# A change to a kernel

A Trainium2 kernel in raw Bass. Each change is traced through the code before it is run; then its result is given, and at the end why.

## The inputs

The reference program's inputs, by name, type and shape:

~~~text
x: float32 [4096, 512]
adj: float32 [4096, 4096]
L0_gnn_weight: float32 [512, 512]
L0_gnn_linear_i: float32 [1, 8, 64]
L0_gnn_linear_j: float32 [1, 8, 64]
L1_gnn_Wks: float32 [8, 512, 64]
L1_gnn_Wqs: float32 [8, 512, 64]
L1_gnn_Wvs: float32 [8, 512, 64]
L1_gnn_Wo: float32 [8, 64, 512]
~~~

## The kernel

This version passes the check below. Parts that the changes do not touch are left out, as marked.

~~~python
import math
from contextlib import ExitStack
import numpy as np
import concourse.bass as bass
from concourse import mybir
F32 = mybir.dt.float32
BF16 = mybir.dt.bfloat16
I32 = mybir.dt.int32
U16 = mybir.dt.uint16
F16 = mybir.dt.float16
F8 = mybir.dt.float8e4
U32 = mybir.dt.uint32
# ... lines 13 to 15 left out
ds = bass.ds
P = 128
N = 4096
D = 512
H = 8
F = D // H
KB = D // P
NT = N // P
CW = 512
C = N // CW
TC = CW // P
U = C * H
PIECES = N // CW
VG = 2 * F + 2
VA = 2 * F + 1
BIG = 2.0 ** 56
STEEP = 2.0 ** 60
VSCALE = 4096.0
PSHIFT = 8.0 * 25 * math.log(2.0)
# ... lines 35 to 40 stand in the diff
class Chain:
    def __init__(self, eng, sem):
        self.eng, self.sem, self.base, self.n = eng, sem, 0, 0
    def at(self, base):
        self.base, self.n = base, 0
    def __call__(self, ins):
        self.n += 1
        ins.then_inc(self.sem, 1)
        self.eng.wait_ge(self.sem, self.base + self.n)
def gate(eng, passed):
    eng.sem_inc(passed, 1)
class Space:
    def __init__(self, nc, ctx, tag):
        self.nc, self.ctx, self.tag = nc, ctx, tag
    def sb(self, name, shape, dt):
        return self.ctx.enter_context(self.nc.sbuf_tensor(f"{self.tag}_{name}", shape, dt))
    def ps(self, name, shape, dt):
        return self.ctx.enter_context(self.nc.psum_tensor(f"{self.tag}_{name}", shape, dt))
    def sem(self, name):
        return self.ctx.enter_context(self.nc.semaphore(f"{self.tag}_{name}"))
def make_constants(nc, k):
    with ExitStack() as ctx:
        s = Space(nc, ctx, "c")
        made = s.sem("made")
        block = ctx.enter_context(nc.Block())
        @block.gpsimd
        def _(pool):
            nc.gpsimd.memset(k.identf[:], 0.0).then_inc(made, 1)
            pool.wait_ge(made, 1)
            nc.gpsimd.affine_select(out=k.identf[:], in_=k.identf[:], compare_op=ALU.not_equal, fill=1.0, base=0,
                                    pattern=[[-1, P]], channel_multiplier=1).then_inc(made, 1)
        @block.vector
        def _(dve):
            dve.wait_ge(made, 2)
            hi = float(np.float16(8 * IDENTITY_BIAS))
            nc.vector.tensor_copy(k.identb[:], k.identf[:])
            nc.vector.tensor_copy(k.identh[:], k.identf[:])
            nc.vector.tensor_scalar(k.bias_hi[:], k.identf[:], hi, None, ALU.mult)
            nc.vector.tensor_scalar(k.bias_lo[:], k.identf[:], 8 * IDENTITY_BIAS - hi, None, ALU.mult)
            nc.vector.tensor_scalar(k.offdiag[:], k.identf[:], -1.0, 1.0, ALU.mult, ALU.add)
            nc.vector.tensor_scalar(k.edgediag[:], k.identf[:], EDGE, None, ALU.mult)
            nc.vector.memset(k.ones[:], 1.0)
            nc.vector.memset(k.minus_big[:], -BIG)
def project_gat(nc, k, x, weight, linear_i, linear_j, scr):
    with ExitStack() as ctx:
# ... lines 86 to 88 left out
        wl = s.sb("wl", [P, D], F32)
        w2 = s.sb("w2", [P, KB, 2 * H], F32)
        xs = s.sb("xs", [P, 2, TC, D], F32)
        xT = s.sb("xT", [P, 2, KB, CW], F32)
        wh = s.sb("wh", [P, NT, D], F32)
# ... lines 94 to 97 left out
        turned = s.ps("turned", [P, 2, D], F32)
# ... lines 99 to 102 left out
        folded, chain = s.sem("folded"), s.sem("chain")
        t_done, t_copied = s.sem("t_done"), s.sem("t_copied")
# ... lines 105 to 107 left out
        block = ctx.enter_context(nc.Block())
        x_c = x.rearrange("(n p) d -> p n d", p=P)
        @block.sync
        def _(sp):
            sp.dma_start(w[:], weight.rearrange("(k p) n -> p k n", p=P)).then_inc(loaded_w, 16)
            for n, lin_dram in enumerate((linear_i, linear_j)):
                sp.dma_start(lin[:, n, :], lin_dram.rearrange("a h f -> (a h f)").partition_broadcast(P)).then_inc(loaded_w, 16)
            sp.dma_start(xs[:, 0], x_c[:, 0:TC, :]).then_inc(loaded_x[0], 16)
            sp.dma_start(xs[:, 1], x_c[:, TC:2 * TC, :]).then_inc(loaded_x[1], 16)
            with sp.Fori(0, C // 2 - 1) as i:
                for b in range(2):
                    sp.wait_ge(t_done, TC * (2 * i + b + 1))
                    sp.dma_start(xs[:, b], x_c[:, ds((2 * i + b + 2) * TC, TC), :]).then_inc(loaded_x[b], 16)
            sp.wait_ge(aT_copied, C + 1)
            sp.dma_start(scr.a_i[:, :], aT[0:H, :]).then_inc(stored, 16)
            sp.wait_ge(topped, 2)
            sp.dma_start(scr.top_a[:, :], topT[:]).then_inc(stored, 16)
            sp.dma_start(scr.top_wh[:, :], top[:]).then_inc(stored, 16)
            sp.wait_ge(stored, 48)
# ... lines 127 to 188 left out
        def _(act):
            act.sem_inc(wh_copied, 3)
            with act.Fori(0, C // 2) as i:
                for b in range(2):
                    for t in range(TC):
                        n = TC * (2 * i + b) + t
                        act.wait_ge(wh_done, n + 1)
                        nc.scalar.copy(wh[:, ds(n, 1), :].rearrange("p a d -> p (a d)"), ps_wh[:, t % 2, :]).then_inc(wh_copied, 1)
                        nc.scalar.copy(aij[:, ds(n, 1), :].rearrange("p a d -> p (a d)"), ps_a[:, t % 2, 0:2 * H]).then_inc(wh_copied, 1)
            act.wait_ge(wh_copied, 2 * NT + 3)
            act.dma_start(scr.wh[:, :, :], wh[:]).then_inc(wh_stored, 16)
            act.wait_ge(wh_stored, 16)
def build_tables(nc, k, adj, scr):
    with ExitStack() as ctx:
        s = Space(nc, ctx, "b")
        tops = s.sb("tops", [P, P + 2 * H], F32)
        shift = s.sb("shift", [P, NT, H], F32)
# ... lines 206 to 212 left out
        wh = s.sb("wh", [P, 4, D], F32)
        prod = s.sb("prod", [P, 4, D], F32)
        tab = s.sb("tab", [P, 2, H, 2, VG], F16)
        loaded, chain, exped = s.sem("loaded"), s.sem("chain"), s.sem("exped")
        ready = s.sem("ready")
        ld = [s.sem(f"ld{i}") for i in range(2)]
        mult, high, low, stored = s.sem("mult"), s.sem("high"), s.sem("low"), [s.sem("stored0"), s.sem("stored1")]
        passed = s.sem("passed")
# ... lines 221 to 224 left out
        turned = s.ps("turned", [P, 2, TC, CW], BF16)
        adj_in = [s.sem(f"adj_in{i}") for i in range(4)]
        cast, masked, t_done, copied = (s.sem(n) for n in ("cast", "masked", "t_done", "copied"))
        row_out = [s.sem("row_out0"), s.sem("row_out1")]
        col_out = [s.sem("col_out0"), s.sem("col_out1")]
        block = ctx.enter_context(nc.Block())
# ... lines 231 to 283 left out
        def _(dve):
# ... lines 285 to 306 left out
            for i in range(0, NT // 2):
# ... lines 308 to 314 left out
                for b in range(2):
                    t = 2 * i + b
                    dve.wait_ge(ld[b], 16 * (i + 1))
                    for z in range(2):
                        nc.vector.tensor_tensor(prod[:, 2 * b + z, :].rearrange("p (h f) -> p h f", f=F),
                                                wh[:, b, :].rearrange("p (h f) -> p h f", f=F),
                                                vg[:, z, ds(t, 1), :].rearrange("p a h -> p h a").to_broadcast([P, H, F]),
                                                ALU.mult).then_inc(mult, 1)
                    for z in range(2):
                        dve.wait_ge(high, 2 * t + z + 1)
                        nc.vector.tensor_tensor(tab[:, b, :, z, F + 1:2 * F + 1], prod[:, 2 * b + z, :].rearrange("p (h f) -> p h f", f=F),
                                                tab[:, b, :, z, 0:F], ALU.subtract).then_inc(low, 1)
        @block.scalar
        def _(act):
            act.sem_inc(col_out[0], 16)
            act.sem_inc(col_out[1], 16)
            act.sem_inc(stored[0], 16)
            act.sem_inc(stored[1], 16)
            act.wait_ge(chain, 4)
            nc.scalar.activation(vf[:, 0], shift[:], ACT.Exp).then_inc(exped, 1)
            nc.scalar.activation(vf[:, 1], shift[:], ACT.Exp, scale=SLOPE).then_inc(exped, 1)
            act.wait_ge(chain, 9)
# ... lines 337 to 339 left out
            for i in range(0, NT // 2):
                for b in range(4):
                    g = 4 * i + b
                    act.wait_ge(t_done, g + 1 + 2)
                    act.wait_ge(col_out[b % 2], 16 * (2 * i + b // 2 + 1))
                    nc.scalar.copy(colm[:, b % 2], turned[:, b % 2], saturate=False).then_inc(copied, 1)
                for b in range(2):
                    t = 2 * i + b
                    act.wait_ge(stored[b], 16 * (i + 1))
                    for z in range(2):
                        nc.scalar.copy(tab[:, b, :, z, F:F + 1], vh[:, z, ds(t, 1), :].rearrange("p a h -> p h a"))
                        nc.scalar.copy(tab[:, b, :, z, 2 * F + 1:VG], vl[:, z, ds(t, 1), :].rearrange("p a h -> p h a"))
                        act.wait_ge(mult, 2 * t + z + 1)
                        nc.scalar.copy(tab[:, b, :, z, 0:F], prod[:, 2 * b + z, :].rearrange("p (h f) -> p h f", f=F)).then_inc(high, 1)
        @block.tensor
        def _(pe):
            pe.sem_inc(copied, 2)
            for i in range(0, G // 4):
                for b in range(4):
                    g = 4 * i + b
                    pe.wait_ge(cast, g + 1)
                    pe.wait_ge(copied, g + 1)
                    for jt in range(TC):
                        for it in range(TC):
# ... lines 364 to 370 stand in the diff
    with ExitStack() as ctx:
        s = Space(nc, ctx, "g")
        strip = s.sb("strip", [P, 2, NT, CW], F8)
        vals = s.sb("vals", [P, 2, NT, 2 * VG], F16)
        arow = s.sb("arow", [P, 2, CW], F32)
        step = s.sb("step", [P, RING, 4, CW], F8)
        pos = s.sb("pos", [P, RING, 4, CW], F8)
# ... lines 378 to 404 stand in the diff
            def load_half(h, b, half):
                tiles = slice(half * NT // 2, (half + 1) * NT // 2)
                sp.dma_start(vals[:, b, tiles], scr.gat_v[h, :, tiles, :]).then_inc(vals_in[half][b], 16)
# ... lines 408 to 417 left out
            for g in range(PIECES // 2, PIECES):
                load_piece(0, g)
# ... lines 420 to 426 stand in the diff
                    sp.wait_ge(neg_made, QUADS * u)
                    gate(sp, passed)
                    for g in range(PIECES):
                        load_piece(c + 1, g)
                if u + 2 < U:
                    sp.wait_ge(multiplied, QUADS * u + QUADS // 2)
                    load_half((h + 2) % H, b, 0)
                    sp.wait_ge(act_stepped, QUADS * (u + 1))
                    sp.wait_ge(own_stepped, QUADS * (u + 1))
# ... lines 436 to 444 stand in the diff
                u, j = n // QUADS, n % QUADS
                h, b = u % H, u % 2
                if j == 0:
                    act.wait_ge(rows_in[b], 16 * (u // 2 + 1))
                if n >= RING:
                    act.wait_ge(pos_made, n - RING + 1)
                for t in range(4):
                    if t != OWN:
                        ins = nc.scalar.activation(step[:, n % RING, t, :], arow[:, b, :], ACT.Sigmoid, scale=STEEP,
                                                   bias=k.steep[:, h, 4 * j + t:4 * j + t + 1], saturate=False)
                ins.then_inc(act_stepped, 1)
        @block.vector
        def _(dve):
# ... lines 458 to 460 left out
            def own_step(n):
# ... lines 462 to 467 left out
                nc.vector.tensor_scalar(step[:, n % RING, OWN, :], arow[:, b, :], k.a_j[:, 4 * j + OWN, h:h + 1], 0.0,
                                        ALU.add, ALU.is_gt, saturate=False).then_inc(own_stepped, 1)
            def positive(n):
# ... lines 471 to 476 left out
                if n >= RING:
                    dve.wait_ge(multiplied, n - RING + 1)
# ... lines 479 to 486 left out
            def evacuate(u):
                c, h, b = u // H, u % H, u % 2
                dve.wait_ge(multiplied, QUADS * (u + 1))
                nc.vector.tensor_tensor(scaled[:], acc[:, b, :, 0:2 * VG].rearrange("p q (z v) -> p q z v", z=2),
                                        k.row_factors[:, c * TC:(c + 1) * TC, h, :].unsqueeze(3).to_broadcast([P, TC, 2, VG]),
# ... lines 492 to 530 stand in the diff
                positive(n)
                if n + 1 < U * QUADS:
                    own_step(n + 1)
# ... lines 534 to 557 stand in the diff
                u, j = n // QUADS, n % QUADS
                b = u % 2
                if j == 0 and u >= 2:
                    pe.wait_ge(evac, u - 1)
                if j % (QUADS // 2) == 0:
                    pe.wait_ge(vals_in[j // (QUADS // 2)][b], 16 * (u // 2 + 1))
                pe.wait_ge(neg_made, n + 1)
                for t in range(4):
                    for it in range(TC):
                        rows = slice(it * P, (it + 1) * P)
                        for edges, lo, hi in ((pos, 0, VG), (neg, VG, 2 * VG)):
                            mm = pe.matmul(acc[:, b, it, lo:hi], edges[:, n % RING, t, rows], vals[:, b, 4 * j + t, lo:hi],
                                           start=j == 0 and t == 0 and lo == 0, stop=j == QUADS - 1 and t == 3, skip_group_check=True)
                mm.then_inc(multiplied, 1)
# ... lines 572 to 737 stand in the diff
    ROWS_B = F + 1
    VW = VA + F + 1
    EARLY = 28
    assert TILES == STEPS
    with ExitStack() as ctx:
        s = Space(nc, ctx, "m")
        kA = s.sb("kA", [P, KSLOTS, N], F16)
        kB = s.sb("kB", [P, SLOTS, N], F16)
        qA = s.sb("qA", [P, SLOTS, CW], F16)
        qB = s.sb("qB", [P, SLOTS, CW], F16)
        qC = s.sb("qC", [P, KSLOTS, CW], F16)
        v = s.sb("v", [P, SLOTS, NT, VA], F16)
        strip = s.sb("strip", [P, NT, CW], F8)
        rows = s.sb("rows", [P, TC, N], BF16)
# ... lines 752 to 758 left out
        num = s.sb("num", [P, TC, F], F32)
        den = s.sb("den", [P, TC, 1], F32)
        rden = s.sb("rden", [P, TC, 1], F32)
# ... lines 762 to 769 left out
        ones_in, strip_fixed, rows_fixed = s.sem("ones_in"), s.sem("strip_fixed"), s.sem("rows_fixed")
# ... lines 771 to 774 left out
        scored, exped, split, multiplied = s.sem("scored"), s.sem("exped"), s.sem("split"), s.sem("multiplied")
        copied, got_used, chain, o_ready = s.sem("copied"), s.sem("got_used"), s.sem("chain"), s.sem("o_ready")
        o_out, passed, passed_p, passed_v = (s.sem(n) for n in ("o_out", "passed", "passed_p", "passed_v"))
        block = ctx.enter_context(nc.Block())
# ... lines 779 to 782 left out
        def _(sp):
# ... lines 784 to 787 left out
            def load_keys(u):
                at, hf, tile, h = place(u)
# ... lines 790 to 1019 left out
            def divide(u):
                dve.wait_ge(got_used, u + 2)
                nc.vector.reciprocal(rden[:], den[:]).then_inc(inverted, 1)
                dve.wait_ge(inverted, u + 1)
                dve.wait_ge(o_out, 16 * (u + 1))
                nc.vector.tensor_tensor(o[:], num[:], rden[:].to_broadcast([P, TC, F]), ALU.mult).then_inc(o_ready, 1)
# ... lines 1026 to 1051 left out
def finish(nc, k, Wo, scr, out):
    with ExitStack() as ctx:
# ... lines 1054 to 1056 left out
        xs = s.sb("xs", [P, 2, TC, D], F32)
# ... lines 1058 to 1060 left out
        bn = s.sb("bn", [P, TC, 6], F32)
        mv = s.sb("mv", [P, TC, 2], F32)
        root = s.sb("root", [P, TC], F32)
        rstd = s.sb("rstd", [P, TC], F32)
        tmp = s.sb("tmp", [P, TC], F32)
        turned = s.ps("turned", [P, 2, D], F32)
        ps_y = s.ps("ps_y", [P, 2, D], F32)
        w_in, c_in = s.sem("w_in"), [s.sem("c_in0"), s.sem("c_in1")]
        t_done, t_copied, y_done, y_added = s.sem("t_done"), s.sem("t_copied"), s.sem("y_done"), s.sem("y_added")
        chain, var_ready, rooted, normed = s.sem("chain"), s.sem("var_ready"), s.sem("rooted"), s.sem("normed")
        z_out, passed, passed_v = [s.sem("z_out0"), s.sem("z_out1")], s.sem("passed"), s.sem("passed_v")
        block = ctx.enter_context(nc.Block())
        o_v = scr.o.rearrange("(n p) d -> p n d", p=P)
        x1_v = scr.x1.rearrange("(n p) d -> p n d", p=P)
# ... lines 1075 to 1077 left out
            def load(c, b):
                sp.dma_start(os_[:, b], o_v[:, ds(c * TC, TC), :]).then_inc(c_in[b], 16)
                sp.dma_start(xs[:, b], x1_v[:, ds(c * TC, TC), :]).then_inc(c_in[b], 16)
# ... lines 1081 to 1122 left out
        def _(dve):
# ... lines 1124 to 1127 left out
            with dve.Fori(0, C // 2) as i:
                for b in range(2):
# ... lines 1130 to 1132 left out
                    for t in range(TC):
# ... lines 1134 to 1137 left out
                        ins = nc.vector.bn_stats(bn[:, t, :], y[:, b, t, :])
                    link(ins)
                    gate(dve, passed_v)
                    for t in range(TC):
                        ins = nc.vector.bn_aggr(mv[:, t, :], bn[:, t, :])
# ... lines 1143 to 1151 left out
                    for t in range(TC):
                        ins = nc.vector.tensor_scalar(z[:, b, t, :], y[:, b, t, :], mv[:, t, 0:1], rstd[:, t:t + 1],
                                                      ALU.subtract, ALU.mult)
                    ins.then_inc(normed, 1)
        @block.scalar
        def _(act):
            def turn(c, t):
                act.wait_ge(t_done, TC * c + t + 1)
                nc.scalar.copy(oT[:, t % 2], turned[:, t % 2, :].rearrange("p (k n) -> p k n", k=KB)).then_inc(t_copied, 1)
            def take_root(c):
                act.wait_ge(var_ready, c + 1)
                nc.scalar.activation(root[:], tmp[:], ACT.Sqrt).then_inc(rooted, 1)
            for t in range(TC):
                turn(0, t)
            with act.Fori(1, C) as c:
                turn(c, 0)
                take_root(c - 1)
                for t in range(1, TC):
                    turn(c, t)
            take_root(C - 1)
class Kept:
    pass
def build(nc, x, adj, weight, linear_i, linear_j, Wks, Wqs, Wvs, Wo, out):
    k, scr = Kept(), Kept()
    with ExitStack() as ctx:
# ... lines 1177 to 1179 left out
        k.identf = s.sb("identf", [P, P], F32)
        k.identb = s.sb("identb", [P, P], BF16)
        k.identh = s.sb("identh", [P, P], F16)
        k.bias_hi = s.sb("bias_hi", [P, P], F16)
        k.bias_lo = s.sb("bias_lo", [P, P], F16)
        k.offdiag = s.sb("offdiag", [P, P], BF16)
        k.ones = s.sb("ones", [P, P], F32)
        k.mean_wh = s.sb("mean_wh", [P, D], F32)
        k.a_i = s.sb("a_i", [P, NT, H], F32)
        k.a_j = s.sb("a_j", [P, NT, H], F32)
        k.steep = s.sb("steep", [P, H, NT], F32)
        k.minus_big = s.sb("minus_big", [P, 1], F32)
# ... lines 1192 to 1198 stand in the diff
        scr.wh = dram("wh", (P, NT, D), F32)
        scr.gat_v = dram("gat_v", (H, P, NT, 2 * VG), F16)
        scr.row_mask = dram("row_mask", (N, N), BF16)
        scr.edge_T = dram("edge_T", (N, N), F8)
        scr.y = dram("y", (N, D), F32)
        scr.x1 = dram("x1", (N, D), F32)
        scr.q_hi = dram("q_hi", (D, N), F16)
        scr.q_lo = dram("q_lo", (D, N), F16)
        scr.k_hi = dram("k_hi", (D, 2 * N), F16)
        scr.k_lo = dram("k_lo", (D, 2 * N), F16)
        scr.v = dram("v", (H, P, 2 * NT, VA), F16)
        scr.offset = dram("offset", (U, CW), F16)
        scr.o = dram("o", (N, D), F32)
# ... lines 1212 to 1219 stand in the diff
def kernel(**inputs):
    import concourse.bacc as _bacc
    from concourse.bass_utils import run_bass_kernel_spmd as _run
# ... lines 1223 to 1228 left out
    args.append(nc.dram_tensor("out_0", (N, D), F32, kind="ExternalOutput").ap())
    build(nc, *args)
    return _run(nc, [arrays], core_ids=[0]).results[0]["out_0"]
~~~

## The check

Each version is built for the chip and then run in the instruction-level simulator with its race detector on. The run must end, and the outputs must be finite and agree with the reference within bounds. A version can fail by a data race, a semaphore race, a deadlock, NaN or inf, wrong values, a read of memory that it has not written, or a refusal by the build. The simulator fills memory that was never written with NaN and refuses most reads of bytes that still belong to an earlier tile.

## Change 1, to the kernel above

~~~diff
--- before.py
+++ after.py
@@ -35,6 +35,7 @@
 HALVE = 2.0 ** -5
 UPPER = 2.0 ** 16
 EDGE = 2.0 ** -6
+WSCALE = 2.0 ** 6
 SLOPE = 0.2
 EPS = 1e-5
 IDENTITY_BIAS = 0.01
@@ -364,7 +365,7 @@
                             mm = pe.transpose(turned[:, b % 2, jt, it * P:(it + 1) * P],
                                               none[:, b % 2, it, jt * P:(jt + 1) * P], k.identb[:])
                     mm.then_inc(t_done, 1)
-def gat(nc, k, x, scr):
+def gat(nc, k, scr):
     QUADS = NT // 4
     RING = 4
     OWN = 3
@@ -378,27 +379,17 @@
         neg = s.sb("neg", [P, RING, 4, CW], F8)
         scaled = s.sb("scaled", [P, TC, 2, VG], F32)
         part = s.sb("part", [P, TC, 2, F + 1], F32)
-        num = s.sb("num", [P, TC, H, F], F32)
-        den = s.sb("den", [P, TC, H], F32)
-        lone = s.sb("lone", [P, TC, H], F32)
-        rden = s.sb("rden", [P, TC, H], F32)
-        xs = s.sb("xs", [P, TC, D], F32)
-        y = s.sb("y", [P, TC, D], F32)
-        y2 = s.sb("y2", [P, TC, D], F32)
-        bn = s.sb("bn", [P, TC, 6], F32)
-        mv = s.sb("mv", [P, TC, 2], F32)
+        num = s.sb("num", [P, 2, TC, H, F], F32)
         acc = s.ps("acc", [P, 2, TC, 512], F32)
         vals_in = [[s.sem(f"vals_in{half}{b}") for b in range(2)] for half in range(2)]
         rows_in = [s.sem("rows_in0"), s.sem("rows_in1")]
         strip_in = [[s.sem(f"strip_in{b}{g}") for g in range(PIECES // 4)] for b in range(2)]
-        x_in, multiplied = s.sem("x_in"), s.sem("multiplied")
+        multiplied = s.sem("multiplied")
         act_stepped, own_stepped, pos_made, neg_made = (s.sem(n) for n in ("act_stepped", "own_stepped", "pos_made", "neg_made"))
-        chain, evac, den_ready = s.sem("chain"), s.sem("evac"), s.sem("den_ready")
-        y_ready, y_normed, y_out, x_used = s.sem("y_ready"), s.sem("y_normed"), s.sem("y_out"), s.sem("x_used")
-        passed, passed_v = s.sem("passed"), s.sem("passed_v")
+        chain, evac, num_ready, passed = (s.sem(n) for n in ("chain", "evac", "num_ready", "passed"))
+        num_out = [s.sem("num_out0"), s.sem("num_out1")]
         block = ctx.enter_context(nc.Block())
         strip_v = scr.edge_T.rearrange("(g t p) i -> p g t i", p=P, g=PIECES)
-        x_v = x.rearrange("(n p) d -> p n d", p=P)
         y_v = scr.y.rearrange("(n p) d -> p n d", p=P)
         @block.sync
         def _(sp):
@@ -420,7 +411,6 @@
             load_rows(0, 1, 1)
             for half in range(2):
                 load_half(1, 1, half)
-            sp.dma_start(xs[:], x_v[:, 0:TC, :]).then_inc(x_in, 16)
             for u in range(U):
                 c, h, b = u // H, u % H, u % 2
                 if h == 0 and c + 1 < C:
@@ -436,9 +426,6 @@
                     load_rows((u + 2) // H, (h + 2) % H, b)
                     sp.wait_ge(multiplied, QUADS * (u + 1))
                     load_half((h + 2) % H, b, 1)
-                if h == 1 and c > 0:
-                    sp.wait_ge(x_used, c)
-                    sp.dma_start(xs[:], x_v[:, c * TC:(c + 1) * TC, :]).then_inc(x_in, 16)
         @block.scalar
         def _(act):
             for n in range(U * QUADS):
@@ -492,39 +479,12 @@
                                         ALU.mult).then_inc(evac, 1)
                 dve.wait_ge(evac, u + 1)
                 link(nc.vector.tensor_tensor(part[:], scaled[:, :, :, 0:F + 1], scaled[:, :, :, F + 1:VG], ALU.add))
-                link(nc.vector.tensor_tensor(num[:, :, h, :], part[:, :, 0, 0:F], part[:, :, 1, 0:F], ALU.add))
-                link(nc.vector.tensor_tensor(den[:, :, h:h + 1], part[:, :, 0, F:F + 1], part[:, :, 1, F:F + 1], ALU.add))
-            def end_chunk(c):
-                link(nc.vector.tensor_scalar(lone[:], den[:], 0.0, None, ALU.is_equal))
-                link(nc.vector.tensor_tensor(den[:], den[:], lone[:], ALU.add))
-                link(nc.vector.reciprocal(den[:], den[:]))
-                nc.vector.tensor_scalar(rden[:], den[:], k.top_wh[:, 0:1], None, ALU.mult).then_inc(den_ready, 1)
-            def divide(c):
-                dve.wait_ge(den_ready, c + 1)
-                link(nc.vector.tensor_tensor(y[:].rearrange("p t (h f) -> p (t h) f", f=F), num[:].rearrange("p t h f -> p (t h) f"),
-                                             rden[:].rearrange("p t h -> p (t h)").unsqueeze(2).to_broadcast([P, TC * H, F]), ALU.mult))
-            def alone(c):
-                if c > 0:
-                    dve.wait_ge(y_out, 16 * c)
-                for t in range(TC):
-                    ins = nc.vector.tensor_tensor(y2[:, t, :].rearrange("p (h f) -> p h f", f=F),
-                                                  lone[:, t, :].unsqueeze(2).to_broadcast([P, H, F]),
-                                                  k.mean_wh[:].rearrange("p (h f) -> p h f", f=F), ALU.mult)
-                link(ins)
-            def residual(c):
-                link(nc.vector.tensor_tensor(y[:], y[:], y2[:], ALU.add))
-                dve.wait_ge(x_in, 16 * (c + 1))
-                nc.vector.tensor_tensor(y2[:], y[:], xs[:], ALU.add).then_inc(y_ready, 1)
-            def norm_chunk(c):
-                dve.wait_ge(y_ready, c + 1)
-                for t in range(TC):
-                    ins = nc.vector.bn_stats(bn[:, t, :], y2[:, t, :])
-                link(ins)
-                gate(dve, passed_v)
-                for t in range(TC):
-                    ins = nc.vector.bn_aggr(mv[:, t, :], bn[:, t, :])
-                link(ins)
-                nc.vector.tensor_copy(k.stats[:, c * TC:(c + 1) * TC, :], mv[:]).then_inc(y_normed, 1)
+                if h == 0 and c >= 2:
+                    dve.wait_ge(num_out[c % 2], 16 * (c // 2))
+                link(nc.vector.tensor_tensor(num[:, c % 2, :, h, :], part[:, :, 0, 0:F], part[:, :, 1, 0:F], ALU.add))
+                if h == H - 1:
+                    dve.sem_inc(num_ready, 1)
+                nc.vector.tensor_tensor(k.den[:, c * TC:(c + 1) * TC, h:h + 1], part[:, :, 0, F:F + 1], part[:, :, 1, F:F + 1], ALU.add)
             own_step(0)
             for n in range(U * QUADS):
                 u, j = n // QUADS, n % QUADS
@@ -534,24 +494,7 @@
                 negative(n)
                 if j == 2 and u > 0:
                     evacuate(u - 1)
-                if u % H == 0 and u > 0:
-                    c = u // H - 1
-                    if j == 2:
-                        end_chunk(c)
-                    if j == 3:
-                        divide(c)
-                    if j == 4:
-                        alone(c)
-                    if j == 5:
-                        residual(c)
-                    if j == 6:
-                        norm_chunk(c)
             evacuate(U - 1)
-            end_chunk(C - 1)
-            divide(C - 1)
-            alone(C - 1)
-            residual(C - 1)
-            norm_chunk(C - 1)
         @block.tensor
         def _(pe):
             for n in range(U * QUADS):
@@ -572,166 +515,255 @@
         @block.gpsimd
         def _(pool):
             for c in range(C):
-                pool.wait_ge(y_ready, c + 1)
-                pool.sem_inc(x_used, 1)
-                pool.dma_start(y_v[:, c * TC:(c + 1) * TC, :], y2[:]).then_inc(y_out, 16)
-            pool.wait_ge(y_out, 16 * C)
-def project_heads(nc, k, Wks, Wqs, Wvs, scr):
+                pool.wait_ge(num_ready, c + 1)
+                pool.dma_start(y_v[:, c * TC:(c + 1) * TC, :], num[:, c % 2].rearrange("p t h f -> p t (h f)")).then_inc(num_out[c % 2], 16)
+            for b in range(2):
+                pool.wait_ge(num_out[b], 16 * C // 2)
+def project_heads(nc, k, x, Wks, Wqs, Wvs, scr):
+    GROUPS = 2 * KB + TC
     with ExitStack() as ctx:
         s = Space(nc, ctx, "p")
-        wq = s.sb("wq", [P, KB, H, F], F32)
-        wk = s.sb("wk", [P, KB, H, F], F32)
-        wv = s.sb("wv", [P, KB, H, F], F32)
-        ys = s.sb("ys", [P, 2, TC, D], F32)
-        xT = s.sb("xT", [P, KB, CW], F32)
+        w = s.sb("w", [P, 3, KB, H, F], F32)
+        wh = s.sb("wh", [P, 3, KB, H, F], F16)
+        wl = s.sb("wl", [P, 3, KB, H, F], F16)
+        nums = s.sb("nums", [P, 2, TC, D], F32)
+        xs = s.sb("xs", [P, 2, TC, D], F32)
+        y = s.sb("y", [P, TC, D], F32)
+        y2 = s.sb("y2", [P, TC, D], F32)
         x1 = s.sb("x1", [P, 2, TC, D], F32)
-        root = s.sb("root", [P, NT], F32)
-        rstd = s.sb("rstd", [P, NT], F32)
-        tmp = s.sb("tmp", [P, NT], F32)
-        shift = s.sb("shift", [P, NT], F32)
+        xTh = s.sb("xTh", [P, 2, KB, CW], F16)
+        xTl = s.sb("xTl", [P, 2, KB, CW], F16)
+        lone = s.sb("lone", [P, TC, H], F32)
+        rden = s.sb("rden", [P, TC, H], F32)
+        bn = s.sb("bn", [P, TC, 6], F32)
+        mv = s.sb("mv", [P, TC, 2], F32)
+        root = s.sb("root", [P, TC], F32)
+        rstd = s.sb("rstd", [P, TC], F32)
+        tmp = s.sb("tmp", [P, TC], F32)
         hi = s.sb("hi", [P, 4, CW], F16)
         lo = s.sb("lo", [P, 4, CW], F16)
         vv = s.sb("vv", [P, 2, H, TC, VA], F16)
         turned = s.ps("turned", [P, 2, D], F32)
         ps = s.ps("ps", [P, 4, CW], F32)
-        w_in, y_in = s.sem("w_in"), [s.sem("y_in0"), s.sem("y_in1")]
-        chain, rooted, normed, t_done, t_copied = s.sem("chain"), s.sem("rooted"), s.sem("normed"), s.sem("t_done"), s.sem("t_copied")
-        done, high, low, ones_in, passed = (s.sem(n) for n in ("done", "high", "low", "ones_in", "passed"))
+        w_in = [s.sem(f"w_in{n}") for n in range(3)]
+        y_in = [s.sem("y_in0"), s.sem("y_in1")]
+        w_high, w_low, ones_in, summed = (s.sem(n) for n in ("w_high", "w_low", "ones_in", "summed"))
+        chain, var_ready, rooted, normed = s.sem("chain"), s.sem("var_ready"), s.sem("rooted"), s.sem("normed")
+        t_done, t_high, t_low = s.sem("t_done"), s.sem("t_high"), s.sem("t_low")
+        done, high, low, passed = (s.sem(n) for n in ("done", "high", "low", "passed"))
         out = [s.sem(f"out{b}") for b in range(4)]
         v_out = [s.sem("v_out0"), s.sem("v_out1")]
         x_out = [s.sem("x_out0"), s.sem("x_out1")]
         block = ctx.enter_context(nc.Block())
         y_v = scr.y.rearrange("(n p) d -> p n d", p=P)
+        x_v = x.rearrange("(n p) d -> p n d", p=P)
         x1_v = scr.x1.rearrange("(n p) d -> p n d", p=P)
-        GROUPS = 2 * KB + TC
         @block.sync
         def _(sp):
-            sp.dma_start(ys[:, 0], y_v[:, 0:TC, :]).then_inc(y_in[0], 16)
-            for w, src in ((wq, Wqs), (wk, Wks), (wv, Wvs)):
-                for kb in range(KB):
-                    sp.dma_start(w[:, kb], src[:, kb * P:(kb + 1) * P, :].rearrange("h p f -> p h f")).then_inc(w_in, 16)
-            sp.dma_start(ys[:, 1], y_v[:, TC:2 * TC, :]).then_inc(y_in[1], 16)
-            def chunk(i, b, more):
-                c = 2 * i + b
+            def load(c):
+                tiles = slice(c * TC, (c + 1) * TC)
+                sp.dma_start(nums[:, c % 2], y_v[:, tiles, :]).then_inc(y_in[c % 2], 16)
+                sp.dma_start(xs[:, c % 2], x_v[:, tiles, :]).then_inc(y_in[c % 2], 16)
+            def store_x1(c):
                 sp.wait_ge(normed, TC * (c + 1))
                 gate(sp, passed)
-                sp.dma_start(x1_v[:, ds(c * TC, TC), :], x1[:, b]).then_inc(x_out[b], 16)
-                if more:
-                    sp.dma_start(ys[:, b], y_v[:, ds((c + 2) * TC, TC), :]).then_inc(y_in[b], 16)
+                sp.dma_start(x1_v[:, c * TC:(c + 1) * TC, :], x1[:, c % 2]).then_inc(x_out[c % 2], 16)
+            load(0)
+            for n, src in enumerate((Wqs, Wks, Wvs)):
+                for kb in range(KB):
+                    sp.dma_start(w[:, n, kb], src[:, kb * P:(kb + 1) * P, :].rearrange("h p f -> p h f")).then_inc(w_in[n], 16)
+            load(1)
+            store_x1(0)
+            for c in range(C):
+                if c + 2 < C:
+                    sp.wait_ge(summed, c + 1)
+                    gate(sp, passed)
+                    load(c + 2)
                 for g in range(2 * KB):
-                    sp.wait_ge(low, 4 + GROUPS * c + g + 1)
+                    sp.wait_ge(low, GROUPS * c + g + 1)
                     gate(sp, passed)
                     rows = slice((g % KB) * P, (g % KB + 1) * P)
                     if g < KB:
-                        sp.dma_start(scr.q_hi[rows, ds(c * CW, CW)], hi[:, g % 4, :]).then_inc(out[g % 4], 16)
-                        sp.dma_start(scr.q_lo[rows, ds(c * CW, CW)], lo[:, g % 4, :]).then_inc(out[g % 4], 16)
+                        sp.dma_start(scr.q_hi[rows, c * CW:(c + 1) * CW], hi[:, g % 4, :]).then_inc(out[g % 4], 16)
+                        sp.dma_start(scr.q_lo[rows, c * CW:(c + 1) * CW], lo[:, g % 4, :]).then_inc(out[g % 4], 16)
                     else:
-                        for twice in range(2):
-                            sp.dma_start(scr.k_hi[rows, ds(c * CW + twice * N, CW)], hi[:, g % 4, :]).then_inc(out[g % 4], 16)
-                            sp.dma_start(scr.k_lo[rows, ds(c * CW + twice * N, CW)], lo[:, g % 4, :]).then_inc(out[g % 4], 16)
-                sp.wait_ge(low, 4 + GROUPS * (c + 1))
+                        for at in (c * CW, c * CW + N):
+                            sp.dma_start(scr.k_hi[rows, at:at + CW], hi[:, g % 4, :]).then_inc(out[g % 4], 16)
+                            sp.dma_start(scr.k_lo[rows, at:at + CW], lo[:, g % 4, :]).then_inc(out[g % 4], 16)
+                if c + 1 < C:
+                    store_x1(c + 1)
+                sp.wait_ge(low, GROUPS * (c + 1))
                 gate(sp, passed)
-                for twice in range(2):
-                    sp.dma_start(scr.v[:, :, ds(c * TC + twice * NT, TC), :].rearrange("h p t v -> p h (t v)"),
-                                 vv[:, b].rearrange("p h t v -> p h (t v)")).then_inc(v_out[b], 16)
-            with sp.Fori(0, C // 2 - 1) as i:
-                for b in range(2):
-                    chunk(i, b, True)
+                for at in (c * TC, c * TC + NT):
+                    sp.dma_start(scr.v[:, :, at:at + TC, :].rearrange("h p t v -> p h (t v)"),
+                                 vv[:, c % 2].rearrange("p h t v -> p h (t v)")).then_inc(v_out[c % 2], 16)
             for b in range(2):
-                chunk(C // 2 - 1, b, False)
-            for b in range(2):
-                sp.wait_ge(x_out[b], 16 * (C // 2 + 1))
-                sp.wait_ge(v_out[b], 32 * (C // 2 + 1))
+                sp.wait_ge(x_out[b], 16 * C // 2)
+                sp.wait_ge(v_out[b], 32 * C // 2)
             for b in range(4):
-                sp.wait_ge(out[b], 96 * C + 64)
+                sp.wait_ge(out[b], 96 * C)
         @block.vector
         def _(dve):
             link = Chain(dve, chain)
-            link(nc.vector.tensor_scalar(tmp[:], k.stats[:, :, 1], EPS, None, ALU.add))
-            dve.wait_ge(rooted, 1)
-            link(nc.vector.reciprocal(rstd[:], root[:]))
-            link(nc.vector.tensor_tensor(root[:], rstd[:], rstd[:], ALU.mult))
-            link(nc.vector.tensor_tensor(root[:], root[:], tmp[:], ALU.mult))
-            link(nc.vector.tensor_scalar(root[:], root[:], -0.5, 1.5, ALU.mult, ALU.add))
-            link(nc.vector.tensor_tensor(rstd[:], rstd[:], root[:], ALU.mult))
-            link(nc.vector.memset(vv[:], 1.0))
-            dve.sem_inc(ones_in, 1)
-            for b in range(2):
-                dve.sem_inc(x_out[b], 16)
-            with dve.Fori(0, C // 2) as i:
-                for b in range(2):
-                    c = 2 * i + b
-                    dve.wait_ge(y_in[b], 16 * (i + 1))
-                    dve.wait_ge(x_out[b], 16 * (i + 1))
+            def lower_weight(n):
+                dve.wait_ge(w_high, n + 1)
+                nc.vector.scalar_tensor_tensor(out=wl[:, n].rearrange("p k h f -> p (k h f)"), in0=w[:, n].rearrange("p k h f -> p (k h f)"),
+                                               scalar=WSCALE, in1=wh[:, n].rearrange("p k h f -> p (k h f)"),
+                                               op0=ALU.mult, op1=ALU.subtract).then_inc(w_low, 1)
+            def prepare(c, part):
+                b = c % 2
+                if part == 0:
+                    den = k.den[:, c * TC:(c + 1) * TC, :]
+                    link(nc.vector.tensor_scalar(lone[:], den, 0.0, None, ALU.is_equal))
+                    link(nc.vector.tensor_tensor(rden[:], den, lone[:], ALU.add))
+                    link(nc.vector.reciprocal(rden[:], rden[:]))
+                    link(nc.vector.tensor_scalar(rden[:], rden[:], k.top_wh[:, 0:1], None, ALU.mult))
+                    dve.wait_ge(y_in[b], 32 * (c // 2 + 1))
+                    link(nc.vector.tensor_tensor(y[:].rearrange("p t (h f) -> p (t h) f", f=F),
+                                                 nums[:, b].rearrange("p t (h f) -> p (t h) f", f=F),
+                                                 rden[:].rearrange("p t h -> p (t h)").unsqueeze(2).to_broadcast([P, TC * H, F]), ALU.mult))
+                if part == 1:
                     for t in range(TC):
-                        nc.vector.tensor_scalar(x1[:, b, t, :], ys[:, b, t, :], k.stats[:, ds(c * TC + t, 1), 0:1].rearrange("p a s -> p (a s)"),
-                                                rstd[:, ds(c * TC + t, 1)], ALU.subtract, ALU.mult).then_inc(normed, 1)
-                    dve.wait_ge(done, GROUPS * c + 1)
+                        ins = nc.vector.tensor_tensor(y2[:, t, :].rearrange("p (h f) -> p h f", f=F),
+                                                      lone[:, t, :].unsqueeze(2).to_broadcast([P, H, F]),
+                                                      k.mean_wh[:].rearrange("p (h f) -> p h f", f=F), ALU.mult)
+                    link(ins)
+                if part == 2:
+                    link(nc.vector.tensor_tensor(y[:], y[:], y2[:], ALU.add))
+                if part == 3:
+                    nc.vector.tensor_tensor(y[:], y[:], xs[:, b], ALU.add).then_inc(summed, 1)
+                if part == 4:
+                    dve.wait_ge(summed, c + 1)
                     for t in range(TC):
-                        dve.wait_ge(t_done, TC * c + t + 1)
-                        nc.vector.tensor_copy(xT[:, :, t * P:(t + 1) * P],
-                                              turned[:, t % 2, :].rearrange("p (k n) -> p k n", k=KB)).then_inc(t_copied, 1)
-                    for g in range(GROUPS):
-                        dve.wait_ge(high, GROUPS * c + g + 1)
-                        if g < 2 * KB:
-                            nc.vector.tensor_tensor(lo[:, g % 4, :], ps[:, g % 4, :], hi[:, g % 4, :], ALU.subtract).then_inc(low, 1)
+                        ins = nc.vector.bn_stats(bn[:, t, :], y[:, t, :])
+                    link(ins)
+                if part == 5:
+                    for t in range(TC):
+                        ins = nc.vector.bn_aggr(mv[:, t, :], bn[:, t, :])
+                    link(ins)
+                    nc.vector.tensor_scalar(tmp[:], mv[:, :, 1], EPS, None, ALU.add).then_inc(var_ready, 1)
+                if part == 6:
+                    dve.wait_ge(rooted, c + 1)
+                    link(nc.vector.reciprocal(rstd[:], root[:]))
+                    link(nc.vector.tensor_tensor(root[:], rstd[:], rstd[:], ALU.mult))
+                    link(nc.vector.tensor_tensor(root[:], root[:], tmp[:], ALU.mult))
+                    link(nc.vector.tensor_scalar(root[:], root[:], -0.5, 1.5, ALU.mult, ALU.add))
+                    link(nc.vector.tensor_tensor(rstd[:], rstd[:], root[:], ALU.mult))
+                if part == 7:
+                    if c >= 2:
+                        dve.wait_ge(x_out[b], 16 * (c // 2))
+                        dve.wait_ge(t_done, TC * (c - 1))
+                    for t in range(TC):
+                        nc.vector.tensor_scalar(x1[:, b, t, :], y[:, t, :], mv[:, t, 0:1], rstd[:, t:t + 1],
+                                                ALU.subtract, ALU.mult).then_inc(normed, 1)
+            def lower_x(c, t):
+                dve.wait_ge(t_high, TC * c + t + 1)
+                nc.vector.tensor_tensor(xTl[:, c % 2, :, t * P:(t + 1) * P], turned[:, t % 2, :].rearrange("p (k n) -> p k n", k=KB),
+                                        xTh[:, c % 2, :, t * P:(t + 1) * P], ALU.subtract).then_inc(t_low, 1)
+            def lower(c, g):
+                dve.wait_ge(high, GROUPS * c + g + 1)
+                if g < 2 * KB:
+                    nc.vector.scalar_tensor_tensor(out=lo[:, g % 4, :], in0=ps[:, g % 4, :], scalar=1.0 / WSCALE, in1=hi[:, g % 4, :],
+                                                   op0=ALU.mult, op1=ALU.subtract).then_inc(low, 1)
+                else:
+                    t = g - 2 * KB
+                    nc.vector.scalar_tensor_tensor(out=vv[:, c % 2, :, t, 0:F], in0=ps[:, g % 4, :].rearrange("p (h f) -> p h f", f=F),
+                                                   scalar=1.0 / WSCALE, in1=vv[:, c % 2, :, t, F:2 * F],
+                                                   op0=ALU.mult, op1=ALU.subtract).then_inc(low, 1)
+            for part in range(6):
+                prepare(0, part)
+            lower_weight(0)
+            prepare(0, 6)
+            prepare(0, 7)
+            nc.vector.memset(vv[:], 1.0).then_inc(ones_in, 1)
+            for t in range(TC):
+                lower_x(0, t)
+            lower_weight(1)
+            lower_weight(2)
+            for c in range(C):
+                for g in range(GROUPS):
+                    lower(c, g)
+                    if c + 1 < C:
+                        if g < 8:
+                            prepare(c + 1, g)
+                        if g == 9 or g == 10:
+                            lower_x(c + 1, 2 * (g - 9))
+                            lower_x(c + 1, 2 * (g - 9) + 1)
+        @block.tensor
+        def _(pe):
+            def turn(c, t):
+                pe.wait_ge(normed, TC * c + t + 1)
+                if TC * c + t >= 2:
+                    pe.wait_ge(t_low, TC * c + t - 1)
+                for kb in range(KB):
+                    mm = pe.transpose(turned[:, t % 2, kb * P:(kb + 1) * P], x1[:, c % 2, t, kb * P:(kb + 1) * P], k.identf[:])
+                mm.then_inc(t_done, 1)
+            def group(c, g):
+                b, n = c % 2, g // KB
+                if c == 0 and g % KB == 0:
+                    pe.wait_ge(w_low, n + 1)
+                if g == 0:
+                    pe.wait_ge(t_low, TC * (c + 1))
+                if GROUPS * c + g >= 4:
+                    pe.wait_ge(low, GROUPS * c + g - 3)
+                for kb in range(KB):
+                    for at, (wx, xx) in enumerate(((wh, xTh), (wl, xTh), (wh, xTl))):
+                        first, last = kb == 0 and at == 0, kb == KB - 1 and at == 2
+                        if n < 2:
+                            fb = g % KB
+                            mm = pe.matmul(ps[:, g % 4, :], wx[:, n, kb, 2 * fb:2 * fb + 2, :].rearrange("p h f -> p (h f)"), xx[:, b, kb, :],
+                                           start=first, stop=last)
                         else:
                             t = g - 2 * KB
-                            nc.vector.tensor_tensor(vv[:, b, :, t, 0:F], ps[:, g % 4, :].rearrange("p (h f) -> p h f", f=F),
-                                                    vv[:, b, :, t, F:2 * F], ALU.subtract).then_inc(low, 1)
-        @block.tensor
-        def _(pe):
-            pe.sem_inc(low, 4)
-            pe.sem_inc(done, 1)
-            pe.sem_inc(t_copied, 2)
-            pe.wait_ge(w_in, 16 * 3 * KB)
-            with pe.Fori(0, C // 2) as i:
-                for b in range(2):
-                    c = 2 * i + b
-                    for t in range(TC):
-                        pe.wait_ge(normed, TC * c + t + 1)
-                        pe.wait_ge(t_copied, TC * c + t + 1)
-                        for kb in range(KB):
-                            mm = pe.transpose(turned[:, t % 2, kb * P:(kb + 1) * P], x1[:, b, t, kb * P:(kb + 1) * P], k.identf[:])
-                        mm.then_inc(t_done, 1)
-                    pe.wait_ge(t_copied, TC * (c + 1) + 2)
-                    for g in range(GROUPS):
-                        pe.wait_ge(low, GROUPS * c + g + 1)
-                        for kb in range(KB):
-                            if g < 2 * KB:
-                                w, fb = (wq, wk)[g // KB], g % KB
-                                mm = pe.matmul(ps[:, g % 4, :], w[:, kb, 2 * fb:2 * fb + 2, :].rearrange("p h f -> p (h f)"), xT[:, kb, :],
-                                               start=kb == 0, stop=kb == KB - 1)
-                            else:
-                                t = g - 2 * KB
-                                mm = pe.matmul(ps[:, g % 4, :], xT[:, kb, t * P:(t + 1) * P], wv[:, kb].rearrange("p h f -> p (h f)"),
-                                               start=kb == 0, stop=kb == KB - 1)
-                        mm.then_inc(done, 1)
+                            mm = pe.matmul(ps[:, g % 4, :], xx[:, b, kb, t * P:(t + 1) * P], wx[:, n, kb].rearrange("p h f -> p (h f)"),
+                                           start=first, stop=last)
+                mm.then_inc(done, 1)
+            for t in range(TC):
+                turn(0, t)
+            for c in range(C):
+                for g in range(GROUPS):
+                    group(c, g)
+                    if c + 1 < C and (g == 9 or g == 10):
+                        turn(c + 1, 2 * (g - 9))
+                        turn(c + 1, 2 * (g - 9) + 1)
         @block.scalar
         def _(act):
-            act.wait_ge(chain, 1)
-            nc.scalar.activation(root[:], tmp[:], ACT.Sqrt).then_inc(rooted, 1)
-            for b in range(2):
-                act.sem_inc(v_out[b], 32)
-            for b in range(4):
-                act.sem_inc(out[b], 64)
+            def raise_x(c, t):
+                act.wait_ge(t_done, TC * c + t + 1)
+                nc.scalar.copy(xTh[:, c % 2, :, t * P:(t + 1) * P], turned[:, t % 2, :].rearrange("p (k n) -> p k n", k=KB)).then_inc(t_high, 1)
+            def take_root(c):
+                act.wait_ge(var_ready, c + 1)
+                nc.scalar.activation(root[:], tmp[:], ACT.Sqrt).then_inc(rooted, 1)
+            def raise_out(c, g):
+                act.wait_ge(done, GROUPS * c + g + 1)
+                if g < 2 * KB:
+                    if c > 0 or g >= KB:
+                        act.wait_ge(out[g % 4], 96 * c + 32 * (g // KB))
+                    nc.scalar.activation(hi[:, g % 4, :], ps[:, g % 4, :], ACT.Copy, scale=1.0 / WSCALE).then_inc(high, 1)
+                else:
+                    t = g - 2 * KB
+                    if t == 0 and c >= 2:
+                        act.wait_ge(v_out[c % 2], 32 * (c // 2))
+                    nc.scalar.activation(vv[:, c % 2, :, t, F:2 * F], ps[:, g % 4, :].rearrange("p (h f) -> p h f", f=F), ACT.Copy,
+                                         scale=1.0 / WSCALE).then_inc(high, 1)
+            for n in range(3):
+                act.wait_ge(w_in[n], 16 * KB)
+                nc.scalar.activation(wh[:, n].rearrange("p k h f -> p (k h f)"), w[:, n].rearrange("p k h f -> p (k h f)"), ACT.Copy,
+                                     scale=WSCALE).then_inc(w_high, 1)
+                if n == 0:
+                    take_root(0)
+            for t in range(TC):
+                raise_x(0, t)
             act.wait_ge(ones_in, 1)
-            with act.Fori(0, C // 2) as i:
-                for b in range(2):
-                    c = 2 * i + b
-                    for g in range(GROUPS):
-                        act.wait_ge(done, GROUPS * c + g + 2)
-                        if g < KB:
-                            act.wait_ge(out[g % 4], 96 * c + 64)
-                            nc.scalar.copy(hi[:, g % 4, :], ps[:, g % 4, :]).then_inc(high, 1)
-                        elif g < 2 * KB:
-                            act.wait_ge(out[g % 4], 96 * c + 64 + 32)
-                            nc.scalar.copy(hi[:, g % 4, :], ps[:, g % 4, :]).then_inc(high, 1)
-                        else:
-                            t = g - 2 * KB
-                            if t == 0:
-                                act.wait_ge(v_out[b], 32 * (i + 1))
-                            nc.scalar.copy(vv[:, b, :, t, F:2 * F], ps[:, g % 4, :].rearrange("p (h f) -> p h f", f=F)).then_inc(high, 1)
+            for c in range(C):
+                for g in range(GROUPS):
+                    raise_out(c, g)
+                    if c + 1 < C:
+                        if g == 5:
+                            take_root(c + 1)
+                        if g == 9 or g == 10:
+                            raise_x(c + 1, 2 * (g - 9))
+                            raise_x(c + 1, 2 * (g - 9) + 1)
 def attend(nc, k, scr):
     WIDE = 2 * CW
     STEPS, ERING, SLOTS, KSLOTS, TILES, LAG = NT // 2, 4, 3, 4, TC * N // WIDE, 3
@@ -1192,7 +1224,7 @@
         k.edgediag = s.sb("edgediag", [P, P], BF16)
         k.row_factors = s.sb("row_factors", [P, NT, H, 2], F32)
         k.top_wh = s.sb("top_wh", [P, 1], F32)
-        k.stats = s.sb("stats", [P, NT, 2], F32)
+        k.den = s.sb("den", [P, NT, H], F32)
         scr.a_i = dram("a_i", (H, N), F32)
         scr.top_a = dram("top_a", (2 * H, 1), F32)
         scr.top_wh = dram("top_wh", (P, 1), F32)
@@ -1212,8 +1244,8 @@
         make_constants(nc, k)
         project_gat(nc, k, x, weight, linear_i, linear_j, scr)
         build_tables(nc, k, adj, scr)
-        gat(nc, k, x, scr)
-        project_heads(nc, k, Wks, Wqs, Wvs, scr)
+        gat(nc, k, scr)
+        project_heads(nc, k, x, Wks, Wqs, Wvs, scr)
         attend(nc, k, scr)
         finish(nc, k, Wo, scr, out)
 _INS = ["x", "adj", "L0_gnn_weight", "L0_gnn_linear_i", "L0_gnn_linear_j", "L1_gnn_Wks", "L1_gnn_Wqs", "L1_gnn_Wvs", "L1_gnn_Wo"]
~~~

### Trace

1. Hunks in order.
 - `WSCALE = 2.0 ** 6` is new.
 - `gat` loses `x`, the softmax/residual/norm buffers and their semaphores; `num` becomes `[P, 2, TC, H, F]`; `num_ready` and `num_out[2]` are new.
 - SP in `gat` loses the `xs` loads and the `x_used` wait.
 - `evacuate` writes `num[:, c % 2]` and `k.den`; `end_chunk` to `norm_chunk` go.
 - Pool stores `num` into `scr.y`.
 - `project_heads` is rewritten: fp16 split weights and activations, in-phase norm, unrolled chunks, 12 groups per chunk.
 - `k.stats` becomes `k.den` `[P, NT, H]`; the calls change.

2. `gat`, num slots. At h = 0, `dve.wait_ge(num_out[c % 2], 16 * (c // 2))` runs for c >= 2: c=2 needs 16 on slot 0 (store of chunk 0), c=7 needs 48 on slot 1 (chunks 1, 3, 5). The first write of a slot needs no wait. Each slot gets four stores, 64 in all, and pool ends on `16 * C // 2` = 64. Counts agree.

3. Does `dve.sem_inc(num_ready, 1)` fire before the num data lands? It is a sequencer increment, and the Trainium skill's PSUM page warns that such an increment is no completion signal for preceding engine work. Here the preceding line is `link(...)`, whose `then_inc(chain)` is followed by `wait_ge`, so the add for h = 7 has completed, and the earlier heads were linked too. The den add after it is not part of the store. Closed by the link.

4. The den add carries no increment and reads `part`; the next evacuation rewrites `part`. Between them stands the `scaled` operation with its `evac` wait, later on the strict-FIFO Vector queue, so that wait covers the earlier read. `k.den` is first read in the next block. The printed `make_constants` also ends with uncounted Vector writes used by later blocks, so crossing the block is what orders both.

5. Removed waits in `gat`: `x_in`, `x_used`, `y_ready`, `y_out`, `den_ready` lose producer and consumer together in the printed lines. PE still waits `evac`, which `evacuate` still increments. `y_v` remains used by pool, and `num[:, c % 2]` flattened to `[P, TC, 512]` matches `scr.y`.

6. Space in `project_heads`, bytes per partition: w 24576, wh and wl 24576, nums and xs 32768, y and y2 16384, x1 16384, xTh and xTl 16384, hi and lo 8192, vv 2·8·4·129·2 = 16512, small ones under 1 KiB. About 156 KB plus about 11 KB kept is far below 208 KiB. PSUM: turned 2 banks, ps 4 banks, six of eight. `k.den` adds 768 bytes to the other phases, most of whose totals cannot be formed from the printed lines.

7. Loads. `load(c)` adds 32 to `y_in[c % 2]`; the wait `32 * (c // 2 + 1)` is 32 for c=0, 1 and 128 for c=6, 7. `load(c + 2)` follows `summed >= c + 1`, after the last read of nums and xs in part 3. `w_in[n]` gets 4·16 = 64, the wait `16 * KB`. No wait can be met by another slot's increments.

8. `prepare` read-after-write on Vector. lone, rden (three times) and y are linked; part 1 links y2; part 2 links y; part 3 increments `summed` and part 4 waits it; bn and mv are linked; tmp goes through `var_ready` and ACT to `rooted`, which part 6 waits; rstd is linked before part 7. The old code placed a `gate` between bn_stats and bn_aggr and the new code does not. Is the data then exposed? `link(ins)` at the end of part 4 already blocks the queue until the last bn_stats is complete, and FIFO covers the first three. The gate writes no data, so no access loses its order.

9. x1 reuse. For c=2, part 7 waits `x_out[0] >= 16` (store of chunk 0) and `t_done >= 4` (chunk 0 transposed). For c=7: 48 and 24, chunk 5. Both readers are covered. y is rewritten by the next part 0 behind its links on lone and rden, whose waits cover part 7's reads.

10. Transposes. Index m = TC·c + t >= 2 waits `t_low >= m - 1`, so m-2, the previous user of that bank, has been lowered. ACT reads `turned` after `t_done`, DVE after `t_high`, hence never in one bank together. xTh slot c+1 was read by the groups of chunk c-1; matmuls complete in program order (the skill's TensorE page), and `t_done` of chunk c+1 lies behind them.

11. Start-up by hand. DVE runs parts 0–5; ACT does wh[0], then `take_root(0)` on var_ready 1. DVE `lower_weight(0)` needs w_high 1, then parts 6 and 7, memset, `lower_x(0, 0)`. PE turns 0 and 1, then turn 2 needs t_low 1. ACT does wh[1], wh[2], then the raise_x calls. DVE finishes four lowers and weights 1 and 2. No cycle; `ones_in` is raised before ACT reaches its wait.

12. Middle trip, c=3. PE group 10 needs low 36+7 = 43, that is lower(3, 6). PE turns 16 and 17 come after group 9, ACT raises them after raise_out(3, 9), DVE lowers them after lower(3, 9); turns 18 and 19 need t_low 17 and 18, already given. Root: DVE part 5 after lower(3, 5), ACT `take_root(4)` after raise_out(3, 5). DVE part 7 at g=7 needs x_out of chunk 2, stored by SP at the end of its iteration 1. `load(5)` at the start of SP iteration 3 needs summed 4, from chunk 2's loop. Group (4, 0) needs t_low 20, given at g=10. Last trip c=7 skips prepares and turns everywhere alike.

13. Output slots. Each slot per chunk receives 32 from q and 64 from k, 96. ACT waits 96c for q and 96c+32 for k; c=0, g<4 skips. End 768 = `96 * C`. The DMA completion follows `low`, so DVE has finished hi and lo too. vv: two stores of 16 per use, waited as `32 * (c // 2)` from c=2; end 128 per slot. ps reuse: `low >= GROUPS * c + g - 3` frees group g-4, and 12 is divisible by 4.

14. Values. Weights sit scaled by 64 in wh + wl and activations in xTh + xTl; three products omit only wl·xTl, near 2^-22 relative. `scale=1.0 / WSCALE` on ACT and the matching DVE scalar undo the factor. n = 0, 1, 2 maps to Wqs, Wks, Wvs and to q, k, v groups. `start` is on the first of 12 matmuls and `stop` on the last, in one bank with no second open group. Residual and norm formulas match the removed ones.

15. Operand legality: every Vector operation has at most one PSUM input (ps or turned); outputs are SBUF; matmul operands are both fp16; moving width 512 fits one bank; Pool touches only SBUF and DRAM.

16. No fault is found. The riskiest new access is the part 7 rewrite of x1, closed by `dve.wait_ge(t_done, TC * (c - 1))` with the x_out wait; next is the num store, closed by the link before `num_ready`. Remaining doubt lies in the accuracy bound and the 768 extra kept bytes in phases partly left out. The forecast is a pass.

Verdict before the run: it passes the check (chance of passing: 80 in 100).

### Result

The version passed the check. It also gave the right result on a Trainium2 chip.

## Why change 1 passed

A near version failed with a semaphore race:

~~~text
SemaphoreRace: DVE (I-7454) waits for semaphore $158 g_num_out >= 16, which can be met by Pool (I-28003) (incremented it to 16) and also by Pool (I-28005) (incremented it to 32): on hardware the wait may pass after either.
~~~

From that version to this one:

~~~diff
--- before.py
+++ after.py
@@ -387,5 +387,6 @@
         multiplied = s.sem("multiplied")
         act_stepped, own_stepped, pos_made, neg_made = (s.sem(n) for n in ("act_stepped", "own_stepped", "pos_made", "neg_made"))
-        chain, evac, num_ready, num_out, passed = (s.sem(n) for n in ("chain", "evac", "num_ready", "num_out", "passed"))
+        chain, evac, num_ready, passed = (s.sem(n) for n in ("chain", "evac", "num_ready", "passed"))
+        num_out = [s.sem("num_out0"), s.sem("num_out1")]
         block = ctx.enter_context(nc.Block())
         strip_v = scr.edge_T.rearrange("(g t p) i -> p g t i", p=P, g=PIECES)
@@ -480,5 +481,5 @@
                 link(nc.vector.tensor_tensor(part[:], scaled[:, :, :, 0:F + 1], scaled[:, :, :, F + 1:VG], ALU.add))
                 if h == 0 and c >= 2:
-                    dve.wait_ge(num_out, 16 * (c - 1))
+                    dve.wait_ge(num_out[c % 2], 16 * (c // 2))
                 link(nc.vector.tensor_tensor(num[:, c % 2, :, h, :], part[:, :, 0, 0:F], part[:, :, 1, 0:F], ALU.add))
                 if h == H - 1:
@@ -516,6 +517,7 @@
             for c in range(C):
                 pool.wait_ge(num_ready, c + 1)
-                pool.dma_start(y_v[:, c * TC:(c + 1) * TC, :], num[:, c % 2].rearrange("p t h f -> p t (h f)")).then_inc(num_out, 16)
-            pool.wait_ge(num_out, 16 * C)
+                pool.dma_start(y_v[:, c * TC:(c + 1) * TC, :], num[:, c % 2].rearrange("p t h f -> p t (h f)")).then_inc(num_out[c % 2], 16)
+            for b in range(2):
+                pool.wait_ge(num_out[b], 16 * C // 2)
 def project_heads(nc, k, x, Wks, Wqs, Wvs, scr):
     GROUPS = 2 * KB + TC
~~~

The place that could most easily have broken is the two-slot reuse of `num`. DVE raises `num_ready` to 2 in the h = 7 evacuation of chunk 1, before its c = 2, h = 0 wait. Pool may therefore have the stores of chunks 0 and 1 in flight together when DVE wants to overwrite slot 0.

In the near version both stores increment one `num_out`, and DVE waits `16 * (c - 1)` = 16. The message names this: the wait can be met by the Pool increment to 16 and also by the one to 32.

The passing version uses `dve.wait_ge(num_out[c % 2], 16 * (c // 2))` with `.then_inc(num_out[c % 2], 16)`. Chunk 2's store, the next on `num_out[0]`, needs `num_ready` 3, which DVE raises only after its wait for 16. Each semaphore thus has one store in flight when it is waited on. The final waits are 64 per slot.

The deciding rule is in the message, and the Trainium skill's DMA page gives it too: one semaphore per in-flight slot, because a later DMA's early engine increments can fill the count. The near version on a chip: not run.

The trace in hindsight. The forecast was right. Step 2 counted the new waits correctly (16 at c=2, 48 at c=7, 64 at the end), but "Counts agree" does not show why two semaphores are needed: the stores of chunks 0 and 1 can overlap. Step 16 ranks the num store second and closes it with "the link before `num_ready`", which protects the store's source, not the slot reuse.

Step 12 is false in "already given": PE reaches turn 18 after group (3, 10), which waited only for low 43, that is lower(3, 6). `t_low` 17 comes after lower(3, 9), so turns 18 and 19 may wait; DVE needs neither turn to get there, so no cycle forms.

The passing run settles the doubts on accuracy and on the 768 extra bytes in partly unprinted phases.

To carry over. When a store from a double-buffered tile signals the buffer free, check whether the next slot's store can be issued before that wait and before the counted stores have completed; if so, give each slot its own semaphore and confirm that its next store is issued only after the wait has passed or after the counted stores have completed.
